# Group norm, deformable attention, output projection and a convolutional second layer

A Trainium2 kernel in Tile, and a series of changes to it. Each change is traced through the code, then its result is given.

Eight images pass through one loop of 32 rounds per image (8 tiles of 512 pixels times 4 head pairs), each image living in place in one of two SBUF regions with a spare tile, so that `x_tile`, `q_tile` and `out_tile` are neighbouring spots. The tensor engine does the projections, logits, weighted values and denominators into PSUM; the scalar engine takes exponentials into the four `es4` buffers; the vector engine does statistics, reciprocals and scaling. Generators such as `project_q`, `sample` and `layer1` are advanced between rounds, so work on the next and previous images is interleaved with attention in code order. Tracked dependencies and the slots of each tag order reads and writes across engines. Exponentials are taken without a maximum, and `bounds` decides at the end whether a path with the maximum must redo the work.

## The inputs

The reference program's inputs, by name, type and shape:

~~~text
x: float32 [8, 512, 64, 64]
L0_conv_w_q: float32 [512, 512]
L0_conv_w_off1: float32 [64]
L0_conv_b_off1: float32 [64]
L0_conv_w_off2: float32 [2, 64]
L0_conv_w_kv: float32 [1024, 512]
L0_conv_w_out: float32 [512, 512]
L0_conv_b_out: float32 [512]
L1_conv_conv_w: float32 [32, 512]
L1_conv_conv_b: float32 [32]
L1_conv_dw_w: float32 [32, 1, 3, 3]
L1_conv_dw_b: float32 [32]
L1_conv_fc1_w: float32 [256, 1024]
L1_conv_fc1_b: float32 [256]
L1_conv_fc2_w: float32 [1024, 256]
L1_conv_fc2_b: float32 [1024]
L1_conv_de_w: float32 [32, 1, 3, 3]
L1_conv_de_b: float32 [32]
L1_conv_out_w: float32 [512, 32]
L1_conv_out_b: float32 [512]
~~~

## The kernel

This version passes the check below. Parts that the changes do not touch are left out, as marked.

~~~python
from contextlib import ExitStack
import concourse.bass as bass
import concourse.tile as tile
from concourse import mybir
from concourse._compat import with_exitstack
from concourse.masks import make_identity
F32 = mybir.dt.float32
I32 = mybir.dt.int32
AF = mybir.ActivationFunctionType
ALU = mybir.AluOpType
AX = mybir.AxisListType
PSUM = bass.MemoryType.PSUM
DRAM = bass.MemoryType.DRAM
P = 128
B = 8
C = 512
NCC = C // P
HW = 64
N = HW * HW
TP = 512
NT = N // TP
NQ = TP // P
HEADS = 8
DH = 64
NK = 256
SCALE = 0.125
OFF_SCALE = 4.0
CB = 32
ROWS = 16
NB = NK + 32
EPS = 1e-5
V_WOFF1, V_BOFF1, V_BOUT, V_CONVB = 0, 1, 2, 6
V_DWW, V_DWB, V_DEW, V_DEB, V_OUTB, V_FC1B, V_OFF2 = 7, 16, 17, 26, 27, 31, 33
V_N = 37
K_GRP, K_BASE, K_GRPNO = 0, 128, 160
K_N = 176
LOGIT_MAX = 60.0
# ... lines 38 to 53 left out
):
# ... lines 55 to 57 left out
    cpool = ctx.enter_context(tc.tile_pool(name="cpool", bufs=1))
    t2 = ctx.enter_context(tc.tile_pool(name="t2", bufs=2))
    gp = ctx.enter_context(tc.tile_pool(name="gp", bufs=2))
    small = ctx.enter_context(tc.tile_pool(name="small", bufs=1))
    ps_s = ctx.enter_context(tc.tile_pool(name="ps_s", bufs=2, space=PSUM))
    ps_a = ctx.enter_context(tc.tile_pool(name="ps_a", bufs=1, space=PSUM))
    ps_mm = ctx.enter_context(tc.tile_pool(name="ps_mm", bufs=2, space=PSUM))
    dpool = ctx.enter_context(tc.tile_pool(name="dpool", bufs=2, space=DRAM))
    regions = [cpool.tile([P, NCC, N], F32, name=f"image{j}") for j in range(2)]
    spares = [cpool.tile([P, NCC, TP], F32, name=f"spare{j}") for j in range(2)]
    wbuf = cpool.tile([P, NCC, TP], F32, name="wbuf")
    wflat = wbuf.rearrange("p a n -> p (a n)")
    wout = cpool.tile([P, NCC, C], F32, name="wout")
    kt = cpool.tile([P, NCC, NK], F32, name="kt")
    vt = cpool.tile([P, 2, C], F32, name="vt")
    convw = cpool.tile([P, NCC, CB], F32, name="convw")
    outw = cpool.tile([P, C], F32, name="outw")
    fc2b = cpool.tile([P, NB], F32, name="fc2b")
    place = {b: b for b in range(B)}
    region = {b: b % 2 for b in range(B)}
    def spot(b, k):
        j = region[b]
        k %= NT + 1
        return spares[j] if k == 0 else regions[j][:, :, (k - 1) * TP : k * TP]
    def x_tile(b, t):
        return spot(b, t + 1)
    def q_tile(b, t):
        return spot(b, t)
    def out_tile(b, t):
        return spot(b, t - 1)
    ident = cpool.tile([P, P], F32, name="ident")
    make_identity(nc, ident)
    cst = cpool.tile([P, K_N], F32, name="cst")
    nc.sync.dma_start(cst, consts)
    vec = cpool.tile([P, V_N], F32, name="vec")
    nc.sync.dma_start(vec, vecs)
    nhalf = cpool.tile([P, NCC], F32, name="nhalf")
    nc.vector.memset(nhalf, -0.5)
    sel = cpool.tile([P, 2, CB], F32, name="sel")
# ... lines 97 to 99 left out
    es4 = [cpool.tile([P, 2, TP], F32, name=f"es{i}") for i in range(4)]
    free_es = list(es4)
    fold = cpool.tile([P, CB], F32, name="fold")
# ... lines 103 to 105 left out
    bounds = cpool.tile([P, B, NCC], F32, name="bounds")
    def load_wq():
        nc.sync.dma_start(wbuf, w_qT.rearrange("(cc p) o -> p cc o", p=P))
    def load_wkv(part):
        wv = w_kvT.rearrange("(cc p) o -> p cc o", p=P)
        nc.sync.dma_start(wbuf, wv[:, :, part * C : (part + 1) * C])
    def load_weights_late():
        nc.sync.dma_start(convw, conv_wT.rearrange("(cc p) o -> p cc o", p=P))
        nc.sync.dma_start(outw, out_wT)
        nc.sync.dma_start(fc2b, fc2_bias)
    def load_wout():
        nc.sync.dma_start(wout, w_outT.rearrange("(cc p) o -> p cc o", p=P))
    def col(k, n=1):
        return vec[:, k : k + n]
    def drain(*gens):
        for gen in gens:
            for _ in gen:
                pass
    def new_stats(which, b):
        return small.tile([P, NCC, NT, 6], F32, tag=f"st{which}", name=f"st{which}_{b}")
    def group_stats(st, which, b):
        nm = f"{which}_{b}"
        mv = small.tile([P, NCC, 2], F32, tag="mv", name=f"mv{nm}")
        for cc in range(NCC):
            nc.vector.bn_aggr(mv[:, cc, :], st[:, cc].rearrange("p t s -> p (t s)"))
        mean, var = mv[:, :, 0], mv[:, :, 1]
        yield None
        gps = ps_mm.tile([P, TP], F32, tag="mm", name=f"gps{nm}")
        nc.tensor.matmul(gps[:, :NCC], cst[:, K_GRP : K_GRP + P], mean, start=True, stop=True)
        gs = small.tile([P, 2, NCC], F32, tag=f"gs{which}", name=f"gs{nm}")
        nc.vector.tensor_copy(gs[:, 0], gps[:, :NCC])
        dv = small.tile([P, NCC], F32, tag="dv", name=f"dv{nm}")
# ... lines 138 to 141 left out
        gps2 = ps_mm.tile([P, TP], F32, tag="mm", name=f"gpsb{nm}")
        nc.tensor.matmul(gps2[:, :NCC], cst[:, K_GRP : K_GRP + P], dv, start=True, stop=True)
        ve = small.tile([P, NCC], F32, tag="ve", name=f"ve{nm}")
        nc.vector.tensor_scalar_add(ve, gps2[:, :NCC], EPS)
        nc.gpsimd.tensor_tensor(gs[:, 1], ve, nhalf, ALU.pow)
        return gs
    LATE = 0.01
    offset_in = {}
    both_pools = ((t2, "t2"), (gp, "g"))
    def load_x(b, order=range(NT), queue=nc.sync):
        for t in order:
            queue.dma_start(x_tile(b, t), xs[place[b]][:, :, t * TP : (t + 1) * TP])
    def norm_x(b, st, order=range(NT)):
        for t in order:
            for cc in range(NCC):
                nc.vector.bn_stats(st[:, cc, t, :], x_tile(b, t)[:, cc, :])
                yield None
    def quarters(a):
        h = C // 2
        return [[a[:, 2 * i : 2 * i + 2, h * j : h * (j + 1)] for j in range(2)] for i in range(2)]
    def norm_q(b, st, norms):
        gs = yield from group_stats(st, 0, b)
        shift = small.tile([P, NCC], F32, tag="shift", name=f"shift_{b}")
        def normalise(t, cc):
            xc, scale = x_tile(b, t)[:, cc, :], gs[:, 1, cc : cc + 1]
            if t < 2:
                (nc.vector, nc.gpsimd)[t].tensor_scalar(
                    xc, xc, gs[:, 0, cc : cc + 1], scale, ALU.subtract, ALU.mult
                )
            else:
                nc.scalar.activation(
                    xc, xc, AF.Identity, bias=shift[:, cc : cc + 1], scale=scale
                )
# ... lines 175 to 181 left out
    def project_q(b, normalise, mq, qd, pools, sums, aside=None):
        qd_px = qd.rearrange("(g h p j) d -> h p g (j d)", g=HEADS, p=P, j=2)
        s1, s2, s4, t1, t2_, first = sums
        offset_in[b] = [first, small.tile([P, TP], F32, tag="rb", name=f"qs_{b}")]
        (w11, w21), (w12, w22) = quarters(wbuf)
        V = nc.vector
        def of_weights(n):
            if b == 1:
                return
            if n == 1:
                V.tensor_add(s1, w21, w22)
            elif n == 2:
                V.tensor_sub(s2, s1, w11)
            elif n == 3:
                V.tensor_sub(w21, w11, w21)
            else:
                V.tensor_sub(s4, w12, s2)
        def of_tile(t, n):
            (x11, x12), (x21, x22) = quarters(x_tile(b, t))
            if n == 1:
                V.tensor_sub(t1, x12, x11)
            elif n == 2:
                V.tensor_sub(t2_, x22, t1)
            elif n == 3:
                V.tensor_sub(x12, x22, x12)
            else:
                V.tensor_sub(x21, x21, t2_)
        def product(bank, w, xh):
            for o in range(2):
                for k in range(2):
                    nc.tensor.matmul(
                        bank[:, o * 2 * P : (o + 1) * 2 * P],
                        w[:, k, o * P : (o + 1) * P],
                        xh[:, k, :],
                        start=(k == 0),
                        stop=(k == 1),
                    )
            return bank.rearrange("p (o n) -> p o n", o=2)
        def largest(t, i):
            if mq is not None:
                V.tensor_reduce(
                    mq[:, t, 2 * i : 2 * i + 2],
                    q_tile(b, t)[:, 2 * i : 2 * i + 2, :],
                    axis=AX.X,
                    op=ALU.max,
                    apply_absolute_value=True,
                )
        def activate(t):
            h, i = divmod(t, 4)
            o = offset_in[b][h].rearrange("p (c i r k) -> p c i r k", c=NCC, i=4, k=16)
            nc.scalar.activation(
                o[:, :, i],
                q_tile(b, t).rearrange("p c (r a k b) -> p c r a k b", r=2, a=4, b=4)[
                    :, :, :, 0, :, 0
                ],
                AF.Gelu,
                bias=col(V_BOFF1),
                scale=col(V_WOFF1),
            )
        def one_bank(t, n):
            return ps_mm.tile([P, TP], F32, tag="mm", name=f"pq_{b}_{t}_{n}")
        def two_banks(t, n):
            two = ps_s.tile([P, 2, TP], F32, tag="s", name=f"pq_{b}_{t}_{n}")
            return two[:, 0, :], two[:, 1, :]
        def by_pixel(t, k, bank=(ps_a, "pa")):
            h, ch = divmod(k, 2)
            px = q_tile(b, t)[:, :, 2 * P * h : 2 * P * (h + 1)].rearrange(
                "p c (n j) -> p c j n", j=2
            )
            pt = bank[0].tile([P, 2, 2 * P], F32, tag=bank[1], name=f"pqt_{b}_{t}_{k}")
            for j in range(2):
                for i in range(2):
                    nc.tensor.transpose(
                        pt[:, j, i * P : (i + 1) * P], px[:, 2 * ch + i, j, :], ident
                    )
            pool, tag = pools[k % len(pools)]
            qr = pool.tile([P, C], F32, tag=tag, name=f"qr_{b}_{t}_{k}")
            qr_out = qr.rearrange("p (g j d) -> p j g d", j=2, d=DH)
            qr_in = pt.rearrange("p j (g d) -> p j g d", d=DH)
            if t == NT - 1:
                nc.vector.tensor_copy(qr_out, qr_in)
            else:
                nc.scalar.copy(qr_out, qr_in)
            nc.sync.dma_start(
                qd_px[2 * t + h, :, 4 * ch : 4 * ch + 4, :],
                qr.rearrange("p (g m) -> p g m", g=4),
            )
# ... lines 269 to 271 left out
        for t in range(NT):
            (x11, x12), (x21, x22) = quarters(x_tile(b, t))
            (q11, q12), (q21, q22) = quarters(q_tile(b, t))
            def pixels(k):
                if t:
                    by_pixel(t - 1, k)
                if t + 2 < NT:
                    normalise(t + 2, k)
# ... lines 280 to 320 left out
            V.tensor_add(q12, q12, p3)
            if t == 2 and aside:
                aside()
            elif t + 1 < NT:
                largest(t, 0)
                largest(t, 1)
            yield 2
        activate(NT - 1)
        yield LATE
        for k, bank in (
            (0, (ps_a, "pa")),
            (1, (ps_mm, "mm")),
            (3, (ps_a, "pn")),
            (2, (ps_mm, "mm")),
        ):
            by_pixel(NT - 1, k, bank)
            yield 0.64
        largest(NT - 1, 0)
        largest(NT - 1, 1)
    def free_of(b):
        return spot(b, NT)
    def feats_of(b):
        return free_of(b)[:, 2:4, :].rearrange("p a (c k) -> p a c k", c=2)
    def sample(b, qd):
        free, feats = free_of(b), feats_of(b)
        po = ps_mm.tile([P, TP], F32, tag="mm", name=f"po_{b}")
        for h in range(2):
            for hp in range(NCC):
                k = h * 16 + hp * 4
                nc.tensor.matmul(
                    po[:, k : k + 4],
                    offset_in[b][h][:, hp * P : (hp + 1) * P],
                    col(V_OFF2, 4),
                    start=True,
                    stop=True,
                )
        pos = small.tile([P, 32], F32, tag="pos", name=f"pos_{b}")
# ... lines 358 to 362 left out
        nc.vector.tensor_scalar(pos, pos, 2.0 / 15.0, -1.0, ALU.mult, ALU.add)
        nc.vector.tensor_scalar(pos, pos, 1.0, float(HW), ALU.add, ALU.mult)
        nc.vector.tensor_scalar(pos, pos, -1.0, 0.5, ALU.add, ALU.mult)
        ci = small.tile([P, 32], I32, tag="ci", name=f"ci_{b}")
        nc.vector.tensor_copy(ci, pos)
        lo = small.tile([P, 32], F32, tag="lo", name=f"lo_{b}")
        wgt = small.tile([P, 2, 32], F32, tag="wgt", name=f"wgt_{b}")
        nc.vector.tensor_copy(lo, ci)
        nc.vector.tensor_tensor(wgt[:, 0, :], lo, pos, ALU.is_gt)
        nc.vector.tensor_sub(lo, lo, wgt[:, 0, :])
        nc.vector.tensor_scalar(lo, lo, 0.0, float(HW - 2), ALU.max, ALU.min)
        nc.vector.tensor_sub(wgt[:, 0, :], pos, lo)
        nc.vector.tensor_scalar_add(wgt[:, 1, :], wgt[:, 0, :], -1.0)
        nc.vector.scalar_tensor_tensor(wgt, wgt, -1.0, wgt, ALU.mult, ALU.max)
        nc.vector.tensor_scalar(wgt, wgt, -1.0, 1.0, ALU.mult, ALU.add)
        nc.vector.tensor_scalar_max(wgt, wgt, 0.0)
        lov = lo.rearrange("p (hg a) -> p hg a", a=2)
        wgtv = wgt.rearrange("p k (hg a) -> p k hg a", a=2)
        rowf = small.tile([P, 2, 16], F32, tag="rowf", name=f"rowf_{b}")
        wt = small.tile([P, 2, 16, 2], F32, tag="wt", name=f"wt_{b}")
        nc.vector.scalar_tensor_tensor(
            rowf[:, 0, :], cst[:, K_GRPNO : K_GRPNO + 16], float(N), lov[:, :, 0], ALU.mult, ALU.add
        )
        nc.vector.scalar_tensor_tensor(
            rowf[:, 0, :], lov[:, :, 1], float(HW), rowf[:, 0, :], ALU.mult, ALU.add
        )
        nc.vector.tensor_scalar_add(rowf[:, 1, :], rowf[:, 0, :], float(HW))
        for ky in range(2):
            for kx in range(2):
                nc.vector.tensor_mul(wt[:, ky, :, kx], wgtv[:, ky, :, 1], wgtv[:, kx, :, 0])
        row = small.tile([P, 2, 16], I32, tag="row", name=f"row_{b}")
        nc.vector.tensor_copy(row, rowf)
        held = []
        acc = [free[:, h, :].rearrange("p (g d) -> p g d", d=DH) for h in range(2)]
        def weigh(h, half, ky, g):
            i = h * HEADS + 4 * half
            w = wt[:, ky, i : i + 4, :].unsqueeze(3).to_broadcast([P, 4, 2, DH])
            a = acc[h][:, 4 * half : 4 * half + 4, :]
            nc.vector.tensor_mul(g, g, w)
            if ky == 0:
                nc.vector.tensor_add(a, g[:, :, 0, :], g[:, :, 1, :])
            else:
                nc.vector.tensor_add(a, a, g[:, :, 0, :])
                nc.vector.tensor_add(a, a, g[:, :, 1, :])
        def to_channels(h):
            pt = ps_mm.tile([P, TP], F32, tag="mm", name=f"pf_{b}_{h}")
# ... lines 409 to 419 left out
        for slot in range(2 * len(steps) + 4):
# ... lines 421 to 425 left out
            if n < len(steps):
                h, half, ky = steps[n]
                if not odd:
                    held.append(gp.tile([P, 4, 2, DH], F32, tag="g", name=f"g_{b}_{n}"))
# ... lines 430 to 438 left out
    def project_k(b, mq, w=None):
        feats = feats_of(b)
        for oc in range(NCC):
            pk = ps_mm.tile([P, TP], F32, tag="mm", name=f"pk_{b}_{oc}")
            for cc in range(NCC):
                nc.tensor.matmul(
                    pk[:, :NK],
                    (w[cc // 2][:, cc % 2] if w else wbuf[:, cc])[:, oc * P : (oc + 1) * P],
                    feats[:, cc // 2, cc % 2, :],
                    start=(cc == 0),
                    stop=(cc == NCC - 1),
                )
            nc.scalar.mul(kt[:, oc, :], pk[:, :NK], SCALE)
        if w is None:
            load_wkv(1)
        if mq is not None:
            mk = small.tile([P, 2, NCC], F32, tag="mk", name=f"mk_{b}")
            nc.vector.tensor_reduce(
                mk[:, 0, :], kt, axis=AX.X, op=ALU.max, apply_absolute_value=True
            )
            nc.vector.tensor_reduce(
                mk[:, 1, :], mq.rearrange("p t c -> p c t"), axis=AX.X, op=ALU.max
            )
            nc.vector.tensor_mul(bounds[:, b, :], mk[:, 0, :], mk[:, 1, :])
    def project_v(b, w=None):
        feats = feats_of(b)
        for h in range(2):
            pv = ps_mm.tile([P, TP], F32, tag="mm", name=f"pv_{b}_{h}")
            for cc in range(NCC):
                nc.tensor.matmul(
                    pv,
                    feats[:, cc // 2, cc % 2, h * P : (h + 1) * P],
                    w[cc // 2][:, cc % 2] if w else wbuf[:, cc, :],
                    start=(cc == 0),
                    stop=(cc == NCC - 1),
                )
            nc.scalar.copy(vt[:, h, :], pv)
    exps, sums = {}, {}
    def logits(b, t, hp):
        qt = q_tile(b, t)
        es = exps[b, t, hp] = []
        for kc in range(2):
            ps = ps_s.tile([P, 2, TP], F32, tag="s", name=f"ps_{b}_{t}_{hp}_{kc}")
            for a in range(2):
                r = DH * a
                for k in (0, DH):
                    nc.tensor.matmul(
                        ps[k : k + DH, a, :],
                        kt[r : r + DH, hp, kc * P + k : kc * P + k + DH],
                        qt[r : r + DH, hp, :],
                        start=True,
                        stop=True,
                    )
            e = free_es.pop(0)
            nc.scalar.activation(e, ps, AF.Exp)
            es.append(e)
    def weighted_values(b, t, hp):
        es = exps.pop((b, t, hp))
        pa = ps_a.tile([P, TP], F32, tag="pa", name=f"pa_{b}_{t}_{hp}")
# ... lines 498 to 509 left out
    def add_exps(b, t, hp):
        es = sums[b, t, hp]
        nc.vector.tensor_add(es[0], es[0], es[1])
        free_es.append(es[1])
    denominators, unscaled = {}, []
    def sum_exps(b, t, hp):
        if hp == 1:
            denominators[b, t] = ps_a.tile([P, TP], F32, tag="pn", name=f"pn_{b}_{t}")
        pn = denominators[b, t]
        for i in range(2):
            e = sums.pop((b, t, hp - 1 + i))[0]
            for a in range(2):
                j = 2 * a + i
                nc.tensor.matmul(
                    pn[j * CB : (j + 1) * CB, :],
                    sel[:, hp // 2, :],
                    e[:, a, :],
                    start=(hp == 1),
                    stop=(hp == NCC - 1),
                )
            free_es.append(e)
    def invert(b, t, hp):
        if hp == NCC - 1:
            rn = small.tile([P, TP], F32, tag="rn", name=f"rn_{b}_{t}")
            nc.vector.reciprocal(rn, denominators.pop((b, t)))
            for a in range(2):
                for i in range(2):
                    to, fr = DH * a + CB * (1 - i) + 2 * i, DH * a + CB * i + 2 * i
                    nc.sync.dma_start(rn[to : to + 2, :], rn[fr : fr + 2, :])
            unscaled.extend((b, t, k, rn) for k in range(NCC))
    def scale_two():
        for _ in range(min(2, len(unscaled))):
            b, t, hp, rn = unscaled.pop(0)
            rb = small.tile([P, TP], F32, tag="rb", name=f"rb_{b}_{t}_{hp}")
            nc.vector.stream_shuffle(rb, rn, [2 * (hp % 2) + hp // 2] * 32)
            ao = q_tile(b, t)[:, hp, :]
            nc.vector.tensor_mul(ao, ao, rb)
    def load_residual(b, t, oc, n=1):
        nc.sync.dma_start(
            out_tile(b, t)[:, oc : oc + n, :],
            xs[place[b]][:, oc : oc + n, t * TP : (t + 1) * TP],
        )
    def project_out(b, t, oc, st, between=None):
        ao, xt = q_tile(b, t), out_tile(b, t)
        pp = ps_mm.tile([P, TP], F32, tag="mm", name=f"pp_{b}_{t}_{oc}")
        for hp in range(NCC):
            for r in (0, DH):
                nc.tensor.matmul(
                    pp[r : r + DH, :],
                    wout[:, hp, oc * P + r : oc * P + r + DH],
                    ao[:, hp, :],
                    start=(hp == 0),
                    stop=(hp == NCC - 1),
                )
            if between:
                between(hp)
        nc.vector.scalar_tensor_tensor(
            xt[:, oc, :], pp, col(V_BOUT + oc), xt[:, oc, :], ALU.add, ALU.add
        )
        nc.vector.bn_stats(st[:, oc, t, :], xt[:, oc, :])
    def store(b, t):
        nc.sync.dma_start(outs[place[b]][:, :, t * TP : (t + 1) * TP], out_tile(b, t))
    def attention_max(b, t):
        qt = q_tile(b, t)
        for hp in range(NCC):
            pa = ps_a.tile([P, TP], F32, tag="pa", name=f"pa_{b}_{t}_{hp}")
            for a in range(2):
                hd, r = 2 * hp + a, DH * a
                nm = f"{b}_{t}_{hd}"
                ps = ps_s.tile([P, NQ, NK], F32, tag="s", name=f"ps_{nm}")
# ... lines 580 to 587 left out
                sm = small.tile([P, 2, NQ], F32, tag="sm", name=f"sm_{nm}")
# ... lines 589 to 600 left out
                for kc in range(2):
                    pt = ps_mm.tile([P, TP], F32, tag="mm", name=f"pe_{nm}_{kc}")
# ... lines 603 to 606 left out
                    et = t2.tile([P, TP], F32, tag="t2", name=f"et_{nm}_{kc}")
# ... lines 608 to 616 left out
    def convolve(b, py, cw, h, cc):
        for rb in range(4):
            nc.tensor.matmul(
                py[rb * CB : (rb + 1) * CB, :],
                cw[:, cc, :],
                out_tile(b, 2 * rb + h)[:, cc, :],
                start=(cc == 0),
                stop=(cc == NCC - 1),
            )
    def convolve_mean(pb, cw, gs, cc):
        for rb in range(4):
            nc.tensor.matmul(
                pb[rb * CB : (rb + 1) * CB, :],
                cw[:, cc, :],
                gs[:, 0, cc : cc + 1],
                start=(cc == 0),
                stop=(cc == NCC - 1),
            )
    def last_tile(b, st):
        t, nm = NT - 1, f"last_{b}"
        mv = small.tile([P, NCC, 2], F32, tag="mv", name=f"mv_{nm}")
        gs = small.tile([P, 2, NCC], F32, tag="gs1", name=f"gs_{nm}")
        dv = small.tile([P, NCC], F32, tag="dv", name=f"dv_{nm}")
        ve = small.tile([P, NCC], F32, tag="ve", name=f"ve_{nm}")
        cw = small.tile([P, NCC, CB], F32, tag="cw", name=f"cw_{nm}")
        gps = [ps_a.tile([P, TP], F32, tag=tag, name=f"{tag}_{nm}") for tag in ("pa", "pn")]
        group = cst[:, K_GRP : K_GRP + P]
        def mean(cc):
            c = slice(cc, cc + 1)
            nc.vector.bn_aggr(mv[:, cc, :], st[:, cc].rearrange("p t s -> p (t s)"))
            nc.tensor.matmul(gps[0][:, c], group, mv[:, cc, 0:1], start=True, stop=True)
            nc.vector.tensor_copy(gs[:, 0, c], gps[0][:, c])
            nc.vector.tensor_sub(dv[:, c], mv[:, cc, 0:1], gs[:, 0, c])
            nc.vector.tensor_mul(dv[:, c], dv[:, c], dv[:, c])
            nc.vector.tensor_add(dv[:, c], dv[:, c], mv[:, cc, 1:2])
        def scale(cc):
            c = slice(cc, cc + 1)
            nc.tensor.matmul(gps[1][:, c], group, dv[:, c], start=True, stop=True)
            nc.vector.tensor_scalar_add(ve[:, c], gps[1][:, c], EPS)
            nc.gpsimd.tensor_tensor(gs[:, 1, c], ve[:, c], nhalf[:, c], ALU.pow)
            nc.vector.tensor_scalar(cw[:, cc, :], convw[:, cc, :], gs[:, 1, c], None, ALU.mult)
        def between(oc):
            def step(hp):
                if hp == 0 and oc >= 2:
                    scale(oc - 2)
                elif hp == 2 and oc >= 1:
                    mean(oc - 1)
            return step
        for oc in range(NCC):
            project_out(b, t, oc, st, between(oc))
        py = ps_s.tile([P, 2, TP], F32, tag="s", name=f"py_{nm}")
        pb = ps_s.tile([P, 2, TP], F32, tag="s", name=f"pb_{nm}")[:, 0, 0:1]
        convolve(b, py[:, 0, :], cw, 0, 0)
        scale(2)
        convolve(b, py[:, 1, :], cw, 1, 0)
        convolve(b, py[:, 0, :], cw, 0, 1)
        mean(3)
        convolve(b, py[:, 1, :], cw, 1, 1)
        scale(3)
        for cc in range(NCC - 1):
            convolve_mean(pb, cw, gs, cc)
        for h in range(2):
            convolve(b, py[:, h, :], cw, h, 2)
        convolve_mean(pb, cw, gs, 3)
        for h in range(2):
            convolve(b, py[:, h, :], cw, h, 3)
        return (py[:, 0, :], py[:, 1, :]), pb
    def layer1(b, st, project, place, v, conv=None):
        w2 = {}
        for half in range(2):
            for oc, (pool, tag) in enumerate(both_pools):
                w2[half, oc] = pool.tile([P, 2 * NK], F32, tag=tag, name=f"w2_{b}_{half}_{oc}")
                nc.sync.dma_start(
                    w2[half, oc],
                    fc2_wT[oc * P : (oc + 1) * P, half * 2 * NK : (half + 1) * 2 * NK],
                )
        y = wflat[:, : (ROWS + 1) * (HW + 1)].rearrange("p (r c) -> p r c", c=HW + 1)
        yb = small.tile([P, 1], F32, tag="yb", name=f"yb_{b}")
        if conv:
            nc.vector.memset(y[:, :, 0:1], 0.0)
            nc.vector.memset(y[0:CB, 0:1, :], 0.0)
            py, pb = conv()
            nc.vector.tensor_sub(yb, col(V_CONVB), pb)
            for h in range(2):
                to, fr = y[:, 1 + 8 * h : 9 + 8 * h, 1:], py[h].rearrange("p (r c) -> p r c", c=HW)
                if h:
                    nc.vector.tensor_scalar_add(to, fr, yb)
                else:
                    nc.scalar.activation(to, fr, AF.Identity, bias=yb)
        else:
            gs = yield from group_stats(st, 1, b)
            cw = small.tile([P, NCC, CB], F32, tag="cw", name=f"cw_{b}")
            nc.vector.tensor_mul(cw, convw, gs[:, 1].unsqueeze(2).to_broadcast([P, NCC, CB]))
            yield None
            py = [ps_mm.tile([P, TP], F32, tag="mm", name=f"py_{b}_{h}") for h in range(2)]
# ... lines 712 to 714 left out
            nc.vector.memset(y[:, :, 0:1], 0.0)
            nc.vector.memset(y[0:CB, 0:1, :], 0.0)
            for h in range(2):
                nc.scalar.copy(
                    y[:, 1 + 8 * h : 9 + 8 * h, 1:], py[h].rearrange("p (r c) -> p r c", c=HW)
                )
            pb = ps_mm.tile([P, TP], F32, tag="mm", name=f"pb_{b}")
            for cc in range(NCC):
                convolve_mean(pb[:, 0:1], cw, gs, cc)
            nc.vector.tensor_sub(yb, col(V_CONVB), pb[:, 0:1])
            nc.vector.tensor_scalar_add(y[:, 1:, 1:], y[:, 1:, 1:], yb)
        for rb in range(1, 4):
            nc.vector.tensor_copy(
                y[rb * CB : (rb + 1) * CB, 0, 1:], y[(rb - 1) * CB : rb * CB, ROWS, 1:]
            )
        w1 = place.rearrange("p r (h o) -> p (r h) o", h=2)
        nc.sync.dma_start(w1, fc1_wT.rearrange("(k p) o -> p k o", p=P))
        yield None
        o = (ROWS + 1) * (HW + 1)
        z = wflat[:, o : o + NK]
        z3 = z.rearrange("p (i j) -> p i j", j=32)
        for k in range(9):
            ki, kj = divmod(k, 3)
            yk = y[:, ki : ki + 15 : 2, kj : kj + 63 : 2]
            w = col(V_DWW + k)
            if k == 0:
                nc.vector.tensor_scalar(z3, yk, w, col(V_DWB), ALU.mult, ALU.add)
            else:
                nc.vector.scalar_tensor_tensor(z3, yk, w, z3, ALU.mult, ALU.add)
        yield None
        yield None
        pz = ps_mm.tile([P, TP], F32, tag="mm", name=f"pz_{b}")
        for h in range(2):
            nc.tensor.transpose(pz[:, h * P : (h + 1) * P], z[:, h * P : (h + 1) * P], ident)
        o += NK
        zT = wflat[:, o : o + 2 * P].rearrange("p (h c) -> p h c", h=2)
        nc.vector.tensor_copy(zT, pz[:, : 2 * P].rearrange("p (h c) -> p h c", h=2))
        yield None
        ph = ps_mm.tile([P, TP], F32, tag="mm", name=f"ph_{b}")
        for k in range(8):
            rb, h = divmod(k, 2)
            j = k % 4
            nc.tensor.matmul(
                ph[j * CB : (j + 1) * CB, : 2 * P],
                zT[:, h, rb * CB : (rb + 1) * CB],
                w1[:, k, :],
                start=(k < 4),
# ... lines 762 to 766 left out
        pt = ps_mm.tile([P, TP], F32, tag="mm", name=f"pht_{b}")
# ... lines 768 to 775 left out
        hT = small.tile([P, 2, CB], F32, tag="hT", name=f"hT_{b}")
# ... lines 777 to 781 left out
        pu = ps_mm.tile([P, TP], F32, tag="mm", name=f"pu_{b}")
# ... lines 783 to 804 left out
        def upsample(h, a):
            for c in range(2):
                vk = v[:, h, :].rearrange("p (r c) -> p r c", c=HW)[:, a::2, c::2]
                taps = [
                    (3 * wr + wc, dr, dc)
                    for wr, dr in (((2, 0), (0, 1)) if a else ((1, 0),))
                    for wc, dc in (((2, 0), (0, 1)) if c else ((1, 0),))
                ]
                for n, (k, dr, dc) in enumerate(taps):
                    uk = u[:, 4 * h + dr : 4 * h + dr + 4, dc : dc + 32]
                    w = col(V_DEW + k)
                    if n == 0:
                        nc.vector.tensor_scalar(vk, uk, w, col(V_DEB), ALU.mult, ALU.add)
                    else:
                        nc.vector.scalar_tensor_tensor(vk, uk, w, vk, ALU.mult, ALU.add)
        for h, a in ((0, 0), (0, 1), (1, 0)):
            upsample(h, a)
            yield None
        yield from project(b, v, [lambda: upsample(1, 1)])
    def out_product(po, v, h, oc, rb):
        nc.tensor.matmul(
            po,
            outw[rb * CB : (rb + 1) * CB, oc * P : (oc + 1) * P],
            v[rb * CB : (rb + 1) * CB, h, :],
            start=True,
            stop=True,
        )
    def project_beside(b, v, todo):
        room = spot(b, 0)
        turn = 0
        def buffer(k):
            nonlocal turn
            i, turn = turn, (turn + 1) % 7
            if i < 2:
                return room[:, 2 + i, :]
            if i == 4:
                return room[:, 0, :] if k >= NCC else wflat[:, NCC * TP - TP :]
            pool, tag = ((t2, "t2"), (gp, "g"))[i % 2]
            return pool.tile([P, TP], F32, tag=tag, name=f"part_{b}_{k}_{i}")
        for k in range(2 * NCC):
# ... lines 845 to 850 left out
            for i in range(2):
                po.append(ps_s.tile([P, 2, TP], F32, tag="s", name=f"po1_{b}_{k}_{i}"))
# ... lines 853 to 873 left out
    def project_last(other):
        places = iter((k, cc) for k in range(1, NT) for cc in range(NCC))
        def banks(name):
            for i in range(2):
                ps = ps_s.tile([P, 2, TP], F32, tag="s", name=f"{name}_s{i}")
                for a in range(2):
                    yield ps[:, a, :]
            for i in range(2):
                yield ps_mm.tile([P, TP], F32, tag="mm", name=f"{name}_{i}")
        def project(b, v, rest):
            rest.pop()()
            todo = [(h, oc, rb) for h in range(2) for oc in range(NCC) for rb in range(4)]
            while todo:
                done = []
                for po in banks(f"po1_{b}_{len(todo)}"):
                    if todo:
                        h, oc, rb = todo.pop(0)
                        out_product(po, v, h, oc, rb)
                        done.append((2 * rb + h, oc, po))
                for t, oc, po in done:
                    xt = out_tile(b, t)[:, oc, :]
                    if t in (4, 5):
                        k, cc = next(places)
                        part = spot(other, k)[:, cc, :]
                        nc.scalar.activation(part, po, AF.Identity, bias=col(V_OUTB + oc))
                        nc.gpsimd.tensor_add(xt, xt, part)
                    else:
                        nc.vector.scalar_tensor_tensor(
                            xt, po, col(V_OUTB + oc), xt, ALU.add, ALU.add
                        )
                    nc.sync.dma_start(outs[place[b]][:, oc, t * TP : (t + 1) * TP], xt)
                yield None
        return project
    def layer1_last(b, st, other, conv=None):
        return layer1(b, st, project_last(other), spot(other, 0), wbuf[:, 0:2, :], conv)
    ROUNDS = NT * NCC
    phase = [1]
    LAG = NCC + 2
    names = [(b, t, hp) for b in range(B) for t in range(NT) for hp in range(NCC)]
    st1s, mqs = {}, {}
    def next_image(b):
        n = b + 1
        if b:
            free = spot(b - 1, 0)
            first = layer1(b - 1, st1s.pop(b - 1), project_beside, free, free[:, 0:2, :])
            other, blocks = iter(()), ()
            if n < B:
                st = new_stats(0, n)
                blocks = norm_x(n, st)
                other = norm_q(n, st, norms)
            first_load = 5
            ahead = 4
            slot = 0
            while first:
# ... lines 928 to 932 left out
                if n < B:
                    if first_load <= slot < first_load + NT:
                        load_x(n, (slot - first_load,), nc.gpsimd)
                    if slot == first_load + 2 * NT:
                        load_wq()
                    if phase[0] and (slot == first_load + 3 or slot > first_load + 6):
                        for _ in range(4 if slot == first_load + 3 else 5):
                            if blocks and next(blocks, "end") == "end":
                                blocks = None
                slot += 1
                yield None
            if n < B:
                drain(other)
                while n not in samples:
                    yield None
        if n < B:
            yield from samples[n]
    qds = {}
    norms = {}
    Q_ROUND = 20
    samples = {}
    def make_q(n, sums, aside=None):
        qds[n] = dpool.tile([N * HEADS, DH], F32, tag="qd", name=f"qd_{n}")
        mqs[n] = small.tile([P, NT, NCC], F32, tag=f"mq{n % 2}", name=f"mq_{n}")
        pools = both_pools if n > 1 else both_pools[:1]
        samples[n] = sample(n, qds[n])
        yield from project_q(n, norms[n], mqs[n], qds[n], pools, sums, aside)
        if n:
            load_wkv(0)
    def room_for_sums(tiles):
        places = [tiles[i // 2][:, i % 2, :] for i in range(6)]
        return [p.rearrange("p (k o) -> p k o", k=2) for p in places[:5]] + places[5:]
    with tc.manual_schedule():
        load_x(0)
        load_wq()
        load_x(1)
        wkv = [es4[0:2], es4[2:4]]
        for i in range(2):
            for j in range(2):
                w = w_kvT.rearrange("(cc p) o -> p cc o", p=P)
                nc.sync.dma_start(wkv[i][j], w[:, 2 * j : 2 * j + 2, i * C : (i + 1) * C])
        load_weights_late()
        st = new_stats(0, 0)
        drain(norm_x(0, st))
        shared = [wout[:, i, :].rearrange("p (k o) -> p k o", k=2) for i in range(3)]
        shared += [kt[:, 0:2, :], kt[:, 2:4, :], wout[:, 3, :]]
        drain(norm_q(0, st, norms))
        st = new_stats(0, 1)
        blocks, other = norm_x(1, st), norm_q(1, st, norms)
        for n, step in enumerate(make_q(0, shared)):
            if n >= 3 * NCC and next(blocks, "end") == "end" and n >= 10 * NCC:
                next(other, None)
        drain(other)
        other = make_q(1, shared)
        room = 0
        for step in samples[0]:
            room += 6
            while room > 0:
                room -= next(other, 6) or 6
        drain(other)
        next(samples[1])
        load_wout()
        project_k(0, mqs.pop(0), wkv[0])
        logits(*names[0])
        project_v(0, wkv[1])
        for g in range(len(names)):
            b, r = divmod(g, ROUNDS)
            if r == 0 and b < B:
                beside = next_image(b)
                st1s[b] = new_stats(1, b)
            def fill(room):
                while room > 0:
                    done = next(beside, None)
                    if done is None:
                        break
                    room -= done
            summed = g % 2 == 0 and g > 0
            if g % 2 == 0:
                scale_two()
# ... lines 1012 to 1014 left out
            add_exps(*names[g])
            if r == Q_ROUND and 0 < b < B - 1:
                tiles = [free_es.pop(0) for _ in range(3)]
                made = make_q(b + 1, room_for_sums(tiles), lambda: invert(*names[g - 1]))
                while next(made) != LATE:
                    pass
                free_es.extend(tiles)
                logits(*names[g + 1])
                drain(made)
            else:
                if summed:
                    invert(*names[g - 1])
                if g + 1 < len(names):
                    logits(*names[g + 1])
            if g % 2:
                scale_two()
# ... lines 1031 to 1036 left out
            k = g + 1 - LAG
            if k >= 0 and k % NCC < 2:
                load_residual(*names[k + k % NCC], 2)
            if k >= NCC and k % NCC == 2 and names[k - NCC][0] < B - 1:
                store(*names[k - NCC][:2])
            phase[0] = 1
            if r >= LAG - 1:
                fill(200)
            if b + 1 < B:
                if r == ROUNDS - 2:
                    drain(beside)
                    project_k(b + 1, mqs.pop(b + 1))
                if r == ROUNDS - 1:
                    project_v(b + 1)
        b, t, st = B - 1, NT - 1, st1s.pop(B - 1)
        sum_exps(*names[-1])
        rn = small.tile([P, TP], F32, tag="rn", name="rn_last")
        nc.vector.reciprocal(rn, denominators.pop((b, t)))
        project_out(b, t - 1, 2, st)
        for i in range(2):
            rb = ps_s.tile([P, 2, TP], F32, tag="s", name=f"rb_last_{i}")
            for j in range(2):
                hp = 2 * i + j
                for a in range(2):
                    row = CB * (2 * a + j) + i
                    nc.tensor.matmul(
                        rb[a * DH : (a + 1) * DH, j, :],
                        ident[:, row : row + 1].to_broadcast([P, DH]),
                        rn,
                        start=True,
                        stop=True,
                    )
                ao = q_tile(b, t)[:, hp, :]
                nc.vector.tensor_mul(ao, ao, rb[:, j, :])
        project_out(b, t - 1, 3, st)
        for oc in (0, 2):
            load_residual(b, t, oc, 2)
        drain(layer1_last(b, st, b - 1, lambda: last_tile(b, st)))
    halves = wflat[:, :P]
    nc.vector.memset(halves, 0.0)
    for r in (0, DH):
        nc.vector.memset(halves[r : r + DH, r : r + DH], 1.0)
    pf = ps_mm.tile([P, TP], F32, tag="mm", name="pf_bound")
    nc.tensor.matmul(
        pf[:, : B * NCC], halves, bounds.rearrange("p b c -> p (b c)"), start=True, stop=True
    )
    fl = small.tile([P, 2], F32, tag="fl", name="fl")
    nc.vector.tensor_reduce(fl[:, 0:1], pf[:, : B * NCC], axis=AX.X, op=ALU.max)
    nc.vector.tensor_scalar(fl[:, 1:2], fl[:, 0:1], LOGIT_MAX, None, ALU.is_gt)
    pc = ps_mm.tile([P, TP], F32, tag="mm", name="pf_count")
    ones = wflat[:, P : 2 * P]
    nc.vector.memset(ones, 1.0)
    nc.tensor.matmul(pc[:, 0:1], ones, fl[:, 1:2], start=True, stop=True)
    count = small.tile([P, 1], I32, tag="count", name="count")
    nc.vector.tensor_copy(count, pc[:, 0:1])
    large = nc.values_load(count[0:1, 0:1], min_val=0, max_val=P)
    with tc.If(large > 0):
        with tc.For_i(0, B, 1) as i:
            b = "m"
            place[b], region[b] = i, 0
            qd = dpool.tile([N * HEADS, DH], F32, tag="qd", name=f"qd_{b}")
# ... lines 1098 to 1111 left out
def kernel(**inputs):
# ... lines 1113 to 1117 left out
    def quad(a):
        return np.tile(a, (P // a.shape[0], 1))
    def cols(a):
        return a.reshape(-1, P).T
# ... lines 1122 to 1153 left out
    consts[:, K_GRPNO : K_GRPNO + 16] = np.tile(np.arange(HEADS), 2)
# ... lines 1155 to 1169 left out
    args = [
        nc.dram_tensor(k, v.shape, mybir.dt.from_np(v.dtype), kind="ExternalInput").ap()
        for k, v in arrays.items()
    ]
    args.append(nc.dram_tensor("out_dram", (B, C, N), F32, kind="ExternalOutput").ap())
# ... lines 1175 to 1179 left out
~~~

## The check

Each version is built for the chip and then run in the instruction-level simulator with its race detector on. The run must end, and the outputs must be finite and agree with the reference within bounds. A version can fail by a data race (a PSUM bank conflict among them), a semaphore race, a deadlock, NaN or inf, wrong values, a read of memory that it has not written, or a refusal by the build. The simulator fills memory that was never written with NaN and refuses most reads of bytes that still belong to an earlier tile. Tile gives a tile its slot at its first write; tiles of one tag take their slots in the order in which the code first writes them, while other ready work may be reordered; a deadlock over slots is found when the kernel is built.

## Change 1, to the kernel above

~~~diff
--- before.py
+++ after.py
@@ -147,6 +147,7 @@
         return gs
     LATE = 0.01
     offset_in = {}
+    rest = {}
     both_pools = ((t2, "t2"), (gp, "g"))
     def load_x(b, order=range(NT), queue=nc.sync):
         for t in order:
@@ -335,8 +336,7 @@
         ):
             by_pixel(NT - 1, k, bank)
             yield 0.64
-        largest(NT - 1, 0)
-        largest(NT - 1, 1)
+        rest[b] = lambda: (largest(NT - 1, 0), largest(NT - 1, 1))
     def free_of(b):
         return spot(b, NT)
     def feats_of(b):
@@ -370,12 +370,14 @@
         nc.vector.tensor_copy(lo, ci)
         nc.vector.tensor_tensor(wgt[:, 0, :], lo, pos, ALU.is_gt)
         nc.vector.tensor_sub(lo, lo, wgt[:, 0, :])
+        yield 0
         nc.vector.tensor_scalar(lo, lo, 0.0, float(HW - 2), ALU.max, ALU.min)
         nc.vector.tensor_sub(wgt[:, 0, :], pos, lo)
         nc.vector.tensor_scalar_add(wgt[:, 1, :], wgt[:, 0, :], -1.0)
         nc.vector.scalar_tensor_tensor(wgt, wgt, -1.0, wgt, ALU.mult, ALU.max)
         nc.vector.tensor_scalar(wgt, wgt, -1.0, 1.0, ALU.mult, ALU.add)
         nc.vector.tensor_scalar_max(wgt, wgt, 0.0)
+        yield 0
         lov = lo.rearrange("p (hg a) -> p hg a", a=2)
         wgtv = wgt.rearrange("p k (hg a) -> p k hg a", a=2)
         rowf = small.tile([P, 2, 16], F32, tag="rowf", name=f"rowf_{b}")
@@ -657,9 +659,9 @@
             nc.vector.tensor_scalar(cw[:, cc, :], convw[:, cc, :], gs[:, 1, c], None, ALU.mult)
         def between(oc):
             def step(hp):
-                if hp == 0 and oc >= 2:
+                if hp == 2 and oc >= 2:
                     scale(oc - 2)
-                elif hp == 2 and oc >= 1:
+                if hp == 2 and oc >= 1:
                     mean(oc - 1)
             return step
         for oc in range(NCC):
@@ -954,7 +956,7 @@
     def make_q(n, sums, aside=None):
         qds[n] = dpool.tile([N * HEADS, DH], F32, tag="qd", name=f"qd_{n}")
         mqs[n] = small.tile([P, NT, NCC], F32, tag=f"mq{n % 2}", name=f"mq_{n}")
-        pools = both_pools if n > 1 else both_pools[:1]
+        pools = both_pools if n != 1 else both_pools[:1]
         samples[n] = sample(n, qds[n])
         yield from project_q(n, norms[n], mqs[n], qds[n], pools, sums, aside)
         if n:
@@ -984,12 +986,15 @@
                 next(other, None)
         drain(other)
         other = make_q(1, shared)
+        next(other)
+        rest.pop(0)()
         room = 0
         for step in samples[0]:
-            room += 6
+            room += 6 if step is None else 2
             while room > 0:
                 room -= next(other, 6) or 6
         drain(other)
+        rest.pop(1)()
         next(samples[1])
         load_wout()
         project_k(0, mqs.pop(0), wkv[0])
@@ -1021,6 +1026,7 @@
                 free_es.extend(tiles)
                 logits(*names[g + 1])
                 drain(made)
+                rest.pop(b + 1)()
             else:
                 if summed:
                     invert(*names[g - 1])
@@ -1050,25 +1056,26 @@
                     project_v(b + 1)
         b, t, st = B - 1, NT - 1, st1s.pop(B - 1)
         sum_exps(*names[-1])
+        deal = es4[3][:, 1, :P]
+        nc.gpsimd.memset(deal, 0.0)
+        for q in range(4):
+            nc.gpsimd.tensor_copy(
+                deal[:, CB * q : CB * q + 4].rearrange("p (i k) -> p i k", i=2),
+                ident[:, DH * (q // 2) : DH * (q // 2 + 1)].rearrange("p (i r) -> p i r", i=2)[
+                    :, :, 0:2
+                ],
+            )
         rn = small.tile([P, TP], F32, tag="rn", name="rn_last")
         nc.vector.reciprocal(rn, denominators.pop((b, t)))
         project_out(b, t - 1, 2, st)
-        for i in range(2):
-            rb = ps_s.tile([P, 2, TP], F32, tag="s", name=f"rb_last_{i}")
-            for j in range(2):
-                hp = 2 * i + j
-                for a in range(2):
-                    row = CB * (2 * a + j) + i
-                    nc.tensor.matmul(
-                        rb[a * DH : (a + 1) * DH, j, :],
-                        ident[:, row : row + 1].to_broadcast([P, DH]),
-                        rn,
-                        start=True,
-                        stop=True,
-                    )
-                ao = q_tile(b, t)[:, hp, :]
-                nc.vector.tensor_mul(ao, ao, rb[:, j, :])
+        rows = ps_s.tile([P, 2, TP], F32, tag="s", name="rn_rows")[:, 0, :]
+        nc.tensor.matmul(rows, deal, rn, start=True, stop=True)
         project_out(b, t - 1, 3, st)
+        for hp in range(NCC):
+            rb = small.tile([P, TP], F32, tag="rb", name=f"rb_last_{hp}")
+            nc.vector.stream_shuffle(rb, rows, [2 * (hp % 2) + hp // 2] * 32)
+            ao = q_tile(b, t)[:, hp, :]
+            nc.vector.tensor_mul(ao, ao, rb)
         for oc in (0, 2):
             load_residual(b, t, oc, 2)
         drain(layer1_last(b, st, b - 1, lambda: last_tile(b, st)))
~~~

The change defers the last tile's `largest` calls into `rest`, adds yields to `sample`, moves `scale` within `last_tile`, widens image 0's pools, and replaces the final broadcast matmuls by a `deal` matmul and shuffles. Two things are to be checked: whether `sample` reads `offset_in[0]` before image 1 overwrites the shared buffer, and whether `deal` puts each head's reciprocal in the row that `stream_shuffle` selects.

`shared[5]` is `wout[:, 3, :]`, so `offset_in[0][0]` and `offset_in[1][0]` are the same columns, and `qs_0` and `qs_1` share the one slot of tag "rb". `next(other)` runs image 1 no further than the `yield 2` that closes its tile 0. `activate(0)` reads pixels in every quarter of that tile, and its quarter `q12` is finished by `V.tensor_add(q12, q12, p3)`, with only `largest` before the yield. So `activate(0)` belongs to a later step, and `qs_1` takes its slot at `activate(4)`. The first item of `samples[0]` issues all eight `po` matmuls before the loop body advances `other`: image 0's values are read first.

With a = q // 2, `deal` column 32q+2i+k is `ident` column 64a+32i+k, so row 32q+2i+k of `rows` is row 64a+32i+k of `rn`. The index `2 * (hp % 2) + hp // 2` means i = hp % 2 and k = hp // 2, which is the removed `CB * (2 * a + j) + i`. Quadrants 2a and 2a+1 hold half a of `ao`. Each head gets its own reciprocal.

Verdict: it passes the check.

Result: the version passed the check.

## Change 2, on top of change 1

~~~diff
--- before.py
+++ after.py
@@ -683,7 +683,7 @@
         for h in range(2):
             convolve(b, py[:, h, :], cw, h, 3)
         return (py[:, 0, :], py[:, 1, :]), pb
-    def layer1(b, st, project, place, v, conv=None):
+    def layer1(b, st, project, place, v, conv=None, diag=None):
         w2 = {}
         for half in range(2):
             for oc, (pool, tag) in enumerate(both_pools):
@@ -735,11 +735,16 @@
         o = (ROWS + 1) * (HW + 1)
         z = wflat[:, o : o + NK]
         z3 = z.rearrange("p (i j) -> p i j", j=32)
+        pd = ps_mm.tile([P, TP], F32, tag="mm", name=f"pd_{b}")[:, :NK] if diag else None
         for k in range(9):
             ki, kj = divmod(k, 3)
             yk = y[:, ki : ki + 15 : 2, kj : kj + 63 : 2]
             w = col(V_DWW + k)
-            if k == 0:
+            if diag:
+                nc.tensor.matmul(pd, diag[k], yk, start=(k == 0), stop=(k == 8))
+                if k == 8:
+                    nc.scalar.activation(z, pd, AF.Identity, bias=col(V_DWB))
+            elif k == 0:
                 nc.vector.tensor_scalar(z3, yk, w, col(V_DWB), ALU.mult, ALU.add)
             else:
                 nc.vector.scalar_tensor_tensor(z3, yk, w, z3, ALU.mult, ALU.add)
@@ -819,6 +824,31 @@
                         nc.vector.tensor_scalar(vk, uk, w, col(V_DEB), ALU.mult, ALU.add)
                     else:
                         nc.vector.scalar_tensor_tensor(vk, uk, w, vk, ALU.mult, ALU.add)
+        if diag:
+            for h, tag in enumerate(("pa", "pn")):
+                pv = ps_a.tile([P, TP], F32, tag=tag, name=f"pv_{b}_{h}")
+                phases = pv.rearrange("p (r c) -> p r c", c=HW)
+                for a in range(2):
+                    for c in range(2):
+                        taps = [
+                            (3 * wr + wc, dr, dc)
+                            for wr, dr in (((2, 0), (0, 1)) if a else ((1, 0),))
+                            for wc, dc in (((2, 0), (0, 1)) if c else ((1, 0),))
+                        ]
+                        for n, (k, dr, dc) in enumerate(taps):
+                            nc.tensor.matmul(
+                                phases[:, a::2, c::2],
+                                diag[9 + k],
+                                u[:, 4 * h + dr : 4 * h + dr + 4, dc : dc + 32],
+                                start=(n == 0),
+                                stop=(n == len(taps) - 1),
+                            )
+                if h:
+                    nc.vector.tensor_scalar_add(v[:, h, :], pv, col(V_DEB))
+                else:
+                    nc.scalar.activation(v[:, h, :], pv, AF.Identity, bias=col(V_DEB))
+            yield from project(b, v, [lambda: None])
+            return
         for h, a in ((0, 0), (0, 1), (1, 0)):
             upsample(h, a)
             yield None
@@ -906,8 +936,8 @@
                     nc.sync.dma_start(outs[place[b]][:, oc, t * TP : (t + 1) * TP], xt)
                 yield None
         return project
-    def layer1_last(b, st, other, conv=None):
-        return layer1(b, st, project_last(other), spot(other, 0), wbuf[:, 0:2, :], conv)
+    def layer1_last(b, st, other, conv=None, diag=None):
+        return layer1(b, st, project_last(other), spot(other, 0), wbuf[:, 0:2, :], conv, diag)
     ROUNDS = NT * NCC
     phase = [1]
     LAG = NCC + 2
@@ -1067,6 +1097,12 @@
             )
         rn = small.tile([P, TP], F32, tag="rn", name="rn_last")
         nc.vector.reciprocal(rn, denominators.pop((b, t)))
+        diag = []
+        for k in range(18):
+            d = es4[k // 8][:, k // 4 % 2, k % 4 * P : (k % 4 + 1) * P]
+            w = col((V_DWW if k < 9 else V_DEW - 9) + k)
+            nc.scalar.activation(d, ident, AF.Copy, scale=w)
+            diag.append(d)
         project_out(b, t - 1, 2, st)
         rows = ps_s.tile([P, 2, TP], F32, tag="s", name="rn_rows")[:, 0, :]
         nc.tensor.matmul(rows, deal, rn, start=True, stop=True)
@@ -1078,7 +1114,7 @@
             nc.vector.tensor_mul(ao, ao, rb)
         for oc in (0, 2):
             load_residual(b, t, oc, 2)
-        drain(layer1_last(b, st, b - 1, lambda: last_tile(b, st)))
+        drain(layer1_last(b, st, b - 1, lambda: last_tile(b, st), diag))
     halves = wflat[:, :P]
     nc.vector.memset(halves, 0.0)
     for r in (0, DH):
~~~

The change builds eighteen diagonal matrices in `es4` and uses them, for the last image, to run the depthwise convolution and the upsampling as accumulating matmuls. Two things are to be checked: whether each phase's `start=True` in `pv` leaves the finished phases of that bank intact, and whether the `es4` regions taken by `diag` hold nothing still needed and stay clear of `deal`.

`pv` is one 2 KiB bank seen as 8 rows of 64, and each `(a, c)` owns the 128 elements of `phases[:, a::2, c::2]`. The four groups have 1, 2, 2 and 4 taps, and each reaches its `stop` before the next `start`. The Trainium skill's PSUM page says that a first matmul clears written-bits over the bank but keeps data it does not write. A finished phase gets no further matmul, so its cleared bits change nothing, and `pv` is read only after all nine products. The four phases fill all 512 columns.

`diag` entries 0–7 fill `es4[0]`, 8–15 fill `es4[1]`, and 16 and 17 take columns 0–255 of `es4[2][:, 0]`; `deal` lies in `es4[3][:, 1]`. For the last two head pairs, `logits` popped four buffers; `add_exps` returned two and `sum_exps(*names[-1])` returns the other two before `deal` and `diag` are written. Nothing in `es4` is still owed to attention, and tracked dependencies hold the new writes behind the matmul reads. Entry 9 uses `col(17)`, which is `V_DEW`.

Verdict: it passes the check.

Result: the version passed the check.

## Change 3, on top of change 1

~~~diff
--- before.py
+++ after.py
@@ -986,11 +986,9 @@
                 next(other, None)
         drain(other)
         other = make_q(1, shared)
-        next(other)
-        rest.pop(0)()
         room = 0
         for step in samples[0]:
-            room += 6 if step is None else 2
+            room += 6
             while room > 0:
                 room -= next(other, 6) or 6
         drain(other)
~~~

The change removes the early `next(other)` and the `rest.pop(0)()` call before the `samples[0]` loop, and adds six to `room` at every step of that loop. Two things are to be checked: whether the interleaved loop still finishes both `samples[0]` and `other` in a valid order, and whether every element of image 0's `mq` is written before `project_k` reduces it.

The `enumerate` loop has exhausted `make_q(0, shared)`, and the first item of `samples[0]` issues its eight matmuls on `offset_in[0]` before the body touches `other`. Every pass of `room -= next(other, 6) or 6` subtracts a positive amount, and 6 once `other` has ended, so the inner loop terminates. `drain(other)` completes image 1 and `rest.pop(1)()` writes its last tile's maxima. The interleaving is in order.

`mq_0` is `[P, NT, NCC]`, 32 columns. Inside the loop of `project_q`, `largest(t, 0)` and `largest(t, 1)` stand under `elif t + 1 < NT`, and image 0 passes no `aside`, so t = 0 to 6 fill 28 of them. Tile 7's two calls exist only in the lambda stored by `rest[b] = ...`. The line that called key 0 is deleted; `rest.pop(1)()` and `rest.pop(b + 1)()`, reached with b from 1 to 6, serve keys 1 to 7. Columns 28–31 of `mq_0` stay unwritten.

`project_k(0, mqs.pop(0), wkv[0])` then reduces `mq.rearrange("p t c -> p c t")` over all eight tiles and reads them. On a chip, leftover bytes would enter `bounds`.

Verdict: it reads memory that it has not written, or goes out of bounds.

Result: the version read memory that it had not written, or went out of bounds.

~~~text
RuntimeError: Attempt to read data for sbuf tensor mq_0_202 (id: 35) accessed memory that's partially uninitialized
~~~

## Change 4, on top of change 2

~~~diff
--- before.py
+++ after.py
@@ -735,16 +735,11 @@
         o = (ROWS + 1) * (HW + 1)
         z = wflat[:, o : o + NK]
         z3 = z.rearrange("p (i j) -> p i j", j=32)
-        pd = ps_mm.tile([P, TP], F32, tag="mm", name=f"pd_{b}")[:, :NK] if diag else None
         for k in range(9):
             ki, kj = divmod(k, 3)
             yk = y[:, ki : ki + 15 : 2, kj : kj + 63 : 2]
             w = col(V_DWW + k)
-            if diag:
-                nc.tensor.matmul(pd, diag[k], yk, start=(k == 0), stop=(k == 8))
-                if k == 8:
-                    nc.scalar.activation(z, pd, AF.Identity, bias=col(V_DWB))
-            elif k == 0:
+            if k == 0:
                 nc.vector.tensor_scalar(z3, yk, w, col(V_DWB), ALU.mult, ALU.add)
             else:
                 nc.vector.scalar_tensor_tensor(z3, yk, w, z3, ALU.mult, ALU.add)
~~~

The change returns the last image's depthwise convolution to the vector engine's multiply-add chain, keeping the diagonal matmuls for the upsampling and the code that fills all eighteen matrices. Two things are to be checked: whether `z` is completely written, bias included, before its transposes read it, and whether `diag[9 + k]` still names the matrix of upsampling tap `k`.

`z3` is `z` viewed as 8 × 32, all 256 columns. At k = 0, `nc.vector.tensor_scalar(z3, yk, w, col(V_DWB), ALU.mult, ALU.add)` writes each of them as product plus bias. The eight `scalar_tensor_tensor` calls for k = 1 to 8 add the other taps in place. `yk` takes rows `ki : ki + 15 : 2` and columns `kj : kj + 63 : 2`, at most row 16 and column 64 of the 17 × 65 `y`, so its shape is also 8 × 32. The transposes into `pz` read `z[:, h * P : (h + 1) * P]` later in the code, and their dependency on the last of these writes orders them across engines. Both `pd` and its evacuation are gone together, so no name is left dangling.

The list `diag` still gets 18 entries in order. For an index of 9 or more the weight is `col(V_DEW - 9 + index)`, so `diag[9 + k]` carries `col(V_DEW + k)` on its diagonal, the same column that `upsample` gives tap k. Entries 0–8 are written and left unread, which affects no value.

Verdict: it passes the check.

Result: the version passed the check.

## Change 5, on top of change 2

~~~diff
--- before.py
+++ after.py
@@ -377,7 +377,6 @@
         nc.vector.scalar_tensor_tensor(wgt, wgt, -1.0, wgt, ALU.mult, ALU.max)
         nc.vector.tensor_scalar(wgt, wgt, -1.0, 1.0, ALU.mult, ALU.add)
         nc.vector.tensor_scalar_max(wgt, wgt, 0.0)
-        yield 0
         lov = lo.rearrange("p (hg a) -> p hg a", a=2)
         wgtv = wgt.rearrange("p k (hg a) -> p k hg a", a=2)
         rowf = small.tile([P, 2, 16], F32, tag="rowf", name=f"rowf_{b}")
@@ -659,9 +658,9 @@
             nc.vector.tensor_scalar(cw[:, cc, :], convw[:, cc, :], gs[:, 1, c], None, ALU.mult)
         def between(oc):
             def step(hp):
-                if hp == 2 and oc >= 2:
+                if hp == 0 and oc >= 2:
                     scale(oc - 2)
-                if hp == 2 and oc >= 1:
+                elif hp == 2 and oc >= 1:
                     mean(oc - 1)
             return step
         for oc in range(NCC):
~~~

The change removes the second added yield from `sample` and puts `scale` back at `hp == 0` in `between`, with `mean` at `hp == 2`. Two things are to be checked: whether each `scale(cc)` comes after the `mean(cc)` that fills its column of `dv`, and whether the loop over `samples[0]` still advances `other` without breaking the order on shared buffers.

`mean(cc)` writes `dv[:, c]` and `scale(cc)` reads it through its matmul into `gps[1]`. During `project_out` the order is: oc = 1, `mean(0)`; oc = 2, `scale(0)` at `hp == 0`, then `mean(1)` at `hp == 2`; oc = 3, `scale(1)`, then `mean(2)`. After the loop come `scale(2)`, `mean(3)` and `scale(3)`. Every scale follows its mean, and `mean(oc - 1)` follows the `bn_stats` that ended the preceding `project_out`.

One of the two added `yield 0` lines remains, after `nc.vector.tensor_sub(lo, lo, wgt[:, 0, :])`. It adds 2 to `room`; a `None` step adds 6. `next(other, 6) or 6` always subtracts a positive amount, and `drain(other)` runs what remains. The buffers that image 1's offsets share with image 0's, `wout[:, 3, :]` and the "rb" slot, are read by the `po` matmuls ahead of that yield. The stretch now joined to its predecessor writes `rowf`, `wt` and `row` from `lo`, `wgt` and `cst`. `samples[1]` first runs after `samples[0]` is exhausted, so these one-slot tags pass to image 1 behind image 0's readers.

Verdict: it passes the check.

Result: the version passed the check.

## Change 6, on top of change 1

~~~diff
--- before.py
+++ after.py
@@ -370,7 +370,6 @@
         nc.vector.tensor_copy(lo, ci)
         nc.vector.tensor_tensor(wgt[:, 0, :], lo, pos, ALU.is_gt)
         nc.vector.tensor_sub(lo, lo, wgt[:, 0, :])
-        yield 0
         nc.vector.tensor_scalar(lo, lo, 0.0, float(HW - 2), ALU.max, ALU.min)
         nc.vector.tensor_sub(wgt[:, 0, :], pos, lo)
         nc.vector.tensor_scalar_add(wgt[:, 1, :], wgt[:, 0, :], -1.0)
~~~

The change removes the first of the two added yields from `sample`, so the clamping and weight arithmetic follows the floor computation without a pause. Two things are to be checked: whether `next(samples[1])` still issues all reads of `offset_in[1]` before `load_wout` overwrites `wout`, and whether `lo`, `pos` and `wgt` keep image 1's values until the rest of its `sample` runs.

`offset_in[1]` is read by the eight matmuls into `po`, over h = 0, 1 and four values of `hp`. They stand at the head of `sample`, above `pos` and above the remaining `yield 0`. By the end of `drain(other)`, `activate(NT - 1)` has written the last offsets. So `next(samples[1])` issues all eight before `load_wout()` starts its DMA into `wout`, whose plane 3 is `offset_in[1][0]`. The DMA's dependency on those reads holds it back.

At the remaining `yield 0` `sample(1)` still needs `lo`, through `lov`, and `wgt`, through `wgtv`; `pos` had its last printed use in `nc.vector.tensor_sub(wgt[:, 0, :], pos, lo)`. Their tags have one slot each in `small`, and the next claimant is `sample(2)`. That generator is created by `make_q(2, ...)` at `Q_ROUND` of image 1, whereas `next_image(0)` yields from `samples[1]` and `drain(beside)` leaves it exhausted by round 30 of image 0. All of `sample(1)`'s readers therefore precede the first write that could take a slot, so the values survive the pause.

Verdict: it passes the check.

Result: the version passed the check.

## Change 7, on top of change 1

~~~diff
--- before.py
+++ after.py
@@ -659,9 +659,9 @@
             nc.vector.tensor_scalar(cw[:, cc, :], convw[:, cc, :], gs[:, 1, c], None, ALU.mult)
         def between(oc):
             def step(hp):
-                if hp == 2 and oc >= 2:
+                if hp == 0 and oc >= 2:
                     scale(oc - 2)
-                if hp == 2 and oc >= 1:
+                elif hp == 2 and oc >= 1:
                     mean(oc - 1)
             return step
         for oc in range(NCC):
@@ -956,7 +956,7 @@
     def make_q(n, sums, aside=None):
         qds[n] = dpool.tile([N * HEADS, DH], F32, tag="qd", name=f"qd_{n}")
         mqs[n] = small.tile([P, NT, NCC], F32, tag=f"mq{n % 2}", name=f"mq_{n}")
-        pools = both_pools if n != 1 else both_pools[:1]
+        pools = both_pools if n > 1 else both_pools[:1]
         samples[n] = sample(n, qds[n])
         yield from project_q(n, norms[n], mqs[n], qds[n], pools, sums, aside)
         if n:
~~~

The change puts `scale` back at `hp == 0` in `between`, with `mean` at `hp == 2`, and limits image 0's `qr` tiles to the `t2` pool. Two things are to be checked: whether each `scale(cc)` follows the `mean(cc)` that produces its `dv` column, and whether the two `t2` slots are released in time for every `qr` tile of images 0 and 1.

`scale(cc)` multiplies `dv[:, c]`, which `mean(cc)` fills. With `scale` at `hp == 0` and `mean` at `hp == 2`, oc = 1 gives `mean(0)`, oc = 2 gives `scale(0)` then `mean(1)`, and oc = 3 gives `scale(1)` then `mean(2)`. The lines after the loop give `scale(2)`, `mean(3)`, `scale(3)`. Each column is produced before its use, and `cw[:, 0, :]` is ready before the first `convolve`.

For images 0 and 1 `pools` now has the single entry `(t2, "t2")`, so `k % len(pools)` is 0 and every `qr` takes one of two slots. A `qr` has one writer, the copy from `pt`, and one reader, the `nc.sync.dma_start` issued in the same `by_pixel` call. The copy into the third tile waits for the first tile's DMA, which stands earlier in the code and waits for its own copy. Each wait points backwards in code order, so no circle forms. The `gp` slots stay free for the `g` tiles of `sample(0)`.

Verdict: it passes the check.

Result: the version passed the check.
